# Reordering the tables so a small one comes last, accumulating its parts in PSUM, and reworking the closing sums and the input check

A Trainium2 kernel in raw Bass, reviewed for correctness before it was run.

## The reference

~~~python
import numpy as np
import jax
import jax.numpy as jnp
def _softmax(x, axis=-1):
    return jax.nn.softmax(x, axis=axis)
def _gelu(x):
    return jax.nn.gelu(x, approximate=True)
def _silu(x):
    return jax.nn.silu(x)
def _sigmoid(x):
    return jax.nn.sigmoid(x)
def _layernorm(x, axis=-1, eps=1e-05):
    m = jnp.mean(x, axis=axis, keepdims=True)
    v = jnp.var(x, axis=axis, keepdims=True)
    return (x - m) / jnp.sqrt(v + eps)
def _scatter_add(tgt, idx, src, axis=0):
    return tgt.at[idx].add(src)
def _segment_sum(src, seg, n):
    return jax.ops.segment_sum(src, seg, n)
kernel_name = 'mk_rec_standalone_d1_rec_r8_ec5f32'
def setup_inputs(seed: int=0):
    np.random.seed(seed)
    _w = jnp.asarray
    def _rec_inputs():
        import jax
        import jax.numpy as jnp
        _rk = jax.random.key(seed)
        r_x0 = jax.random.bernoulli(jax.random.fold_in(_rk, 1), 1e-05, (1024, 12500)).astype(jnp.float32)
        r_x1 = jax.random.bernoulli(jax.random.fold_in(_rk, 2), 2e-05, (1024, 6250)).astype(jnp.float32)
        r_x2 = jax.random.bernoulli(jax.random.fold_in(_rk, 3), 5e-05, (1024, 2500)).astype(jnp.float32)
        r_x3 = jax.random.bernoulli(jax.random.fold_in(_rk, 4), 0.0001, (1024, 1250)).astype(jnp.float32)
        r_x4 = jax.random.bernoulli(jax.random.fold_in(_rk, 5), 0.0002, (1024, 625)).astype(jnp.float32)
        r_x5 = jax.random.bernoulli(jax.random.fold_in(_rk, 6), 0.0005, (1024, 250)).astype(jnp.float32)
        r_x6 = jax.random.bernoulli(jax.random.fold_in(_rk, 7), 0.001, (1024, 1000)).astype(jnp.float32)
        r_x7 = jax.random.bernoulli(jax.random.fold_in(_rk, 8), 0.002, (1024, 500)).astype(jnp.float32)
        r_x8 = jax.random.bernoulli(jax.random.fold_in(_rk, 9), 0.005, (1024, 200)).astype(jnp.float32)
        r_x9 = jax.random.bernoulli(jax.random.fold_in(_rk, 10), 0.01, (1024, 100)).astype(jnp.float32)
        return (r_x0, r_x1, r_x2, r_x3, r_x4, r_x5, r_x6, r_x7, r_x8, r_x9)
    r_x0, r_x1, r_x2, r_x3, r_x4, r_x5, r_x6, r_x7, r_x8, r_x9 = _rec_inputs()
    def _L0_rec_setup():
        import jax, jax.numpy as jnp
        import numpy as np
        VOCABS = [12500, 6250, 2500, 1250, 625, 250, 1000, 500, 200, 100]
        BATCH = 1024
        EMB_DIM = 64
        key = jax.random.key(seed)
        inp = {}
        for i, v in enumerate(VOCABS):
            key, k_idx, k_w = jax.random.split(key, 3)
            idx = jax.random.randint(k_idx, (BATCH,), 0, v)
            inp[f'x{i}'] = jax.nn.one_hot(idx, v, dtype=jnp.float32)
            inp[f'w{i}'] = jax.random.normal(k_w, (v, EMB_DIM), dtype=jnp.float32) * 0.05
        return inp
    _L0_rec_all = _L0_rec_setup()
    _L0_rec_in = {k: v for k, v in _L0_rec_all.items() if k in ('w0', 'w1', 'w2', 'w3', 'w4', 'w5', 'w6', 'w7', 'w8', 'w9')}
    del _L0_rec_all
    return {'r_x0': r_x0, 'r_x1': r_x1, 'r_x2': r_x2, 'r_x3': r_x3, 'r_x4': r_x4, 'r_x5': r_x5, 'r_x6': r_x6, 'r_x7': r_x7, 'r_x8': r_x8, 'r_x9': r_x9, 'L0_rec_w0': _L0_rec_in['w0'], 'L0_rec_w1': _L0_rec_in['w1'], 'L0_rec_w2': _L0_rec_in['w2'], 'L0_rec_w3': _L0_rec_in['w3'], 'L0_rec_w4': _L0_rec_in['w4'], 'L0_rec_w5': _L0_rec_in['w5'], 'L0_rec_w6': _L0_rec_in['w6'], 'L0_rec_w7': _L0_rec_in['w7'], 'L0_rec_w8': _L0_rec_in['w8'], 'L0_rec_w9': _L0_rec_in['w9']}
def reference(r_x0, r_x1, r_x2, r_x3, r_x4, r_x5, r_x6, r_x7, r_x8, r_x9, L0_rec_w0, L0_rec_w1, L0_rec_w2, L0_rec_w3, L0_rec_w4, L0_rec_w5, L0_rec_w6, L0_rec_w7, L0_rec_w8, L0_rec_w9):
    import jax
    import jax.numpy as jnp
    def _L0_rec_ref(x0, x1, x2, x3, x4, x5, x6, x7, x8, x9, w0, w1, w2, w3, w4, w5, w6, w7, w8, w9):
        import jax, jax.numpy as jnp
        import numpy as np
        VOCABS = [12500, 6250, 2500, 1250, 625, 250, 1000, 500, 200, 100]
        BATCH = 1024
        EMB_DIM = 64
        xs = [x0, x1, x2, x3, x4, x5, x6, x7, x8, x9]
        ws = [w0, w1, w2, w3, w4, w5, w6, w7, w8, w9]
        embs = [jnp.dot(x, w) for x, w in zip(xs, ws)]
        emb_sum = embs[0]
        q_emb = jnp.dot(xs[0] ** 2, ws[0] ** 2)
        for i in range(1, len(xs)):
            emb_sum = emb_sum + embs[i]
            q_emb = q_emb + jnp.dot(xs[i] ** 2, ws[i] ** 2)
        fm_ans = 0.5 * (emb_sum ** 2 - q_emb)
        return jnp.concatenate([fm_ans] + embs, axis=-1)
    y = _L0_rec_ref(r_x0, r_x1, r_x2, r_x3, r_x4, r_x5, r_x6, r_x7, r_x8, r_x9, L0_rec_w0, L0_rec_w1, L0_rec_w2, L0_rec_w3, L0_rec_w4, L0_rec_w5, L0_rec_w6, L0_rec_w7, L0_rec_w8, L0_rec_w9)
    return y
_drawn_inputs = setup_inputs
def setup_inputs(seed=0):
    import zlib
    import numpy as np
    out = dict(_drawn_inputs(seed))
    spreads = {}
    factors = {}
    for name, (base, spread) in spreads.items():
        noise = np.random.default_rng([zlib.crc32(name.encode()), seed]).standard_normal(out[name].shape)
        drawn = base * np.exp(spread * noise) if base else spread * noise
        out[name] = jnp.asarray(drawn.astype(out[name].dtype))
    for name, factor in factors.items():
        out[name] = (out[name] * factor).astype(out[name].dtype)
    return out
~~~

## The kernel before

This version passed the check below.

~~~python
from contextlib import ExitStack
import concourse.bass as bass
from concourse import mybir
ALU = mybir.AluOpType
ACT = mybir.ActivationFunctionType
F32 = mybir.dt.float32
BF16 = mybir.dt.bfloat16
I32 = mybir.dt.int32
P = 128
D = 64
BATCH = 1024
NB = BATCH // P
PARTS = 6
PD = PARTS * D
VOCABS = [12500, 6250, 2500, 1250, 625, 250, 1000, 500, 200, 100]
NT = len(VOCABS)
TILES = [-(-v // P) for v in VOCABS]
FULL = [2, 2, 2, 2]
ORDER = [
    (8, [[1, 1]]),
    (6, [FULL]),
    (7, [[2, 2]]),
    (4, [[2, 2, 1]]),
    (0, [FULL] * 11 + [[2, 2, 1]] * 2),
    (9, [[1]]),
    (5, [[2]]),
    (1, [FULL] * 5 + [[2, 2], [2, 2, 1]]),
    (3, [[2, 2, 2], [2, 2]]),
    (2, [FULL, [2, 2, 2], [2, 2, 1, 1]]),
]
STEPS = [
    ("load", 8), ("load", 6), ("load", 7), ("load", 4), ("load", 0),
    ("head", 8), ("head", 6), ("stage", 8), ("head", 7), ("stage", 6), ("head", 4), ("stage", 7),
    ("head", 0), ("stage", 4), ("load", 9), ("load", 5), ("load", 1),
    ("rest", 0), ("load", 3), ("load", 2), ("head", 9), ("head", 5), ("head", 1), ("stage", 0), ("stage", 9), ("stage", 5),
    ("rest", 1), ("head", 3), ("stage", 1), ("rest", 3), ("head", 2), ("stage", 3), ("rest", 2),
]
IN_ROOM_OF_0 = (2, 3)
SLOTS = 2 * len(FULL)
CHUNK = max(FULL)
GROUP = sum(FULL)
NGROUPS = sum(len(groups) for _, groups in ORDER)
NCHUNKS = sum(len(g) for _, groups in ORDER for g in groups)
class Group:
    def __init__(self, table, chunk, tile, sizes):
        self.table, self.chunk, self.tile, self.sizes = table, chunk, tile, sizes
        self.tiles = sum(sizes)
        self.last = False
        self.split = self.buffer = self.free_after = None
class Table:
    def __init__(self, table, sizes, chunk):
        self.table, self.groups, tile = table, [], 0
        for s in sizes:
            self.groups.append(Group(table, chunk, tile, s))
            chunk, tile = chunk + len(s), tile + sum(s)
        assert tile == TILES[table]
        self.groups[-1].last = True
        self.end = chunk
        pairs = (sizes.count(FULL) - 1) // 2
        self.pairs = pairs if pairs > 1 else 0
        assert all(s == FULL for s in sizes[:1 + 2 * self.pairs]) or not self.pairs
        self.looped = self.groups[1:3] if self.pairs else []
        self.straight = self.groups[1 + 2 * self.pairs:]
def plan():
    tables, chunk = {}, 0
    for t, sizes in ORDER:
        tables[t] = Table(t, sizes, chunk)
        chunk = tables[t].end
    split, shared = 0, []
    for step, t in STEPS:
        if step not in ("head", "rest"):
            continue
        for group in tables[t].groups[:1] if step == "head" else tables[t].groups[1:]:
            group.split, split = split, split + 1
            if len(tables[t].groups) == 1:
                group.buffer = f"parts_of_{t}"
                continue
            group.buffer = f"parts{len(shared) % 2}"
            if group in tables[t].looped:
                group.free_after = group.chunk - len(group.sizes)
            elif len(shared) >= 2:
                group.free_after = shared[-2].chunk + len(shared[-2].sizes)
            shared.append(group)
    return tables
def rec_kernel(nc, xs, ws, out):
    tables = plan()
    w_first = {}
    total = 0
    for t, _ in ORDER:
        if t not in IN_ROOM_OF_0:
            w_first[t] = total
            total += TILES[t]
    at = w_first[0]
    for t in IN_ROOM_OF_0:
        w_first[t] = at
        at += TILES[t]
    assert at <= w_first[0] + TILES[0]
    x_dram = [x.rearrange("(p t) b -> p (t b)", p=P) for x in xs]
    w_dram = [w.rearrange("(p t) d -> p (t d)", p=P) for w in ws]
    with ExitStack() as ctx:
        def sb(name, shape, dt):
            return ctx.enter_context(nc.sbuf_tensor(name, shape, dt))
        def sem(name):
            return ctx.enter_context(nc.semaphore(name))
        sums = ctx.enter_context(nc.psum_tensor("sums", [P, NB, 512], F32))
        w_all = sb("w_all", [P, total * D], F32)
        x_ring = [sb(f"x_ring{s}", [P, CHUNK * BATCH], F32) for s in range(SLOTS)]
        parts = {f"parts{i}": sb(f"parts{i}", [P, GROUP, PD], BF16) for i in range(2)}
        for t, table in tables.items():
            if len(table.groups) == 1:
                name = table.groups[0].buffer
                parts[name] = sb(name, [P, TILES[t], PD], BF16)
        w_now = sb("w_now", [P, GROUP, D], F32)
        w_rest = sb("w_rest", [P, GROUP, D], F32)
        w_square = sb("w_square", [P, GROUP, D], F32)
        q_rest = sb("q_rest", [P, GROUP, D], F32)
        differs = [sb(f"differs{i}", [P, CHUNK * BATCH], mybir.dt.uint8) for i in range(2)]
        odd_counts = sb("odd_counts", [P, NCHUNKS], F32)
        odd_total = sb("odd_total", [P, 1], F32)
        odd_flag = sb("odd_flag", [1, 1], I32)
        ones = sb("ones", [P, 1], F32)
        zeros = sb("zeros", [P, P], BF16)
        stages = [sb(f"stage{i}", [P, NB, PD], F32) for i in range(2)]
        low_sum = sb("low_sum", [P, NB, D], F32)
        emb_sum = sb("emb_sum", [P, NB, D], F32)
        q_low = sb("q_low", [P, NB, D], F32)[:, :, :]
        q_total = sb("q_total", [P, NB, D], F32)
        q_last = sb("q_last", [P, NB, D], F32)
        out_sb = sb("out_sb", [P, NT + 1, NB, D], F32)
        w_landed = [sem(f"w_landed{t}") for t in range(NT)]
        x_landed = [sem(f"x_landed{s}") for s in range(SLOTS)]
        x_multiplied = sem("x_multiplied")
        x_checked = sem("x_checked")
        w_copied = sem("w_copied")
        w_high = sem("w_high")
        w_middle = sem("w_middle")
        w_rested = sem("w_rested")
        squared = sem("squared")
        q_high = sem("q_high")
        q_middle = sem("q_middle")
        q_rested = sem("q_rested")
        w_low = sem("w_low")
        parts_ready = sem("parts_ready")
        constants = sem("constants")
        bank_summed = sem("bank_summed")
        even_copied = sem("even_copied")
        odd_copied = sem("odd_copied")
        combined = sem("combined")
        fm_ready = sem("fm_ready")
        last_emb = sem("last_emb")
        last_q_copied = sem("last_q_copied")
        last_q_summed = sem("last_q_summed")
        q_chain = sem("q_chain")
        emb_added = sem("emb_added")
        q_added = sem("q_added")
        odd_ready = sem("odd_ready")
        odd_summed = sem("odd_summed")
        flag_ready = sem("flag_ready")
        stored = sem("stored")
        gx_landed = sem("gx_landed")
        gw_landed = sem("gw_landed")
        gx_ready = sem("gx_ready")
        g_multiplied = sem("g_multiplied")
        g_added = sem("g_added")
        g_chain = sem("g_chain")
        g_done = sem("g_done")
        block = ctx.enter_context(nc.Block())
        last_stage = stages[(NT - 1) % 2]
        lower, upper = slice(0, NB // 2), slice(NB // 2, NB)
        def run_head(eng, table, step):
            group = table.groups[0]
            step(group, 0, group.chunk, group.split)
        def run_rest(eng, table, step):
            if table.pairs:
                with eng.Fori(0, table.pairs) as i:
                    for group in table.looped:
                        step(group, i, group.chunk + SLOTS * i, group.split + 2 * i)
            for group in table.straight:
                step(group, 0, group.chunk, group.split)
        def wait_whole(eng, n, b):
            if b < NB - 1:
                eng.wait_ge(bank_summed, (NB - 1) * n + b + 1)
            else:
                eng.wait_ge(x_multiplied, tables[ORDER[n][0]].end)
        def w_tiles(group, i):
            at = (w_first[group.table] + group.tile + 2 * group.tiles * i) * D
            return w_all[:, bass.ds(at, group.tiles * D)].rearrange("p (t d) -> p t d", d=D)
        @block.sync
        def _(sp):
            def load(group, i, k, g):
                at = group.tile + 2 * group.tiles * i
                for c, n in enumerate(group.sizes):
                    slot = (group.chunk + c) % SLOTS
                    if group.chunk + c >= SLOTS:
                        sp.wait_ge(x_multiplied, k + (c + 1 - SLOTS))
                        sp.wait_ge(x_checked, k + (c + 1 - SLOTS))
                    sp.dma_start(x_ring[slot][:, 0:n * BATCH],
                                 x_dram[group.table][:, bass.ds(at * BATCH, n * BATCH)]
                                 ).then_inc(x_landed[slot], 16)
                    at = at + n
            for t, _ in ORDER:
                run_head(sp, tables[t], load)
                run_rest(sp, tables[t], load)
            sp.wait_ge(last_emb, 2)
            sp.dma_start(out[ORDER[-1][0] + 1], out_sb[:, ORDER[-1][0] + 1, :, :]).then_inc(stored, 16)
            sp.wait_ge(fm_ready, 1)
            sp.dma_start(out[0], out_sb[:, 0, :, :]).then_inc(stored, 16)
            sp.wait_ge(flag_ready, 1)
            odd = sp.value_load(odd_flag[0:1, 0:1], min_val=0, max_val=P * NCHUNKS * CHUNK * BATCH)
            sp.wait_ge(stored, 16 * (NT + 1))
            with sp.If(odd != 0):
                for t in range(NT):
                    base = sum(TILES[:t])
                    with sp.Fori(0, TILES[t]) as i:
                        sp.wait_ge(g_multiplied, base + i + 1)
                        sp.dma_start(x_ring[0][:, 0:BATCH],
                                     x_dram[t][:, bass.ds(i * BATCH, BATCH)]).then_inc(gx_landed, 16)
                        sp.dma_start(w_rest[:, 0, :], w_dram[t][:, bass.ds(i * D, D)]
                                     ).then_inc(gw_landed, 16)
                sp.wait_ge(g_done, 1)
                for t in range(NT + 1):
                    sp.dma_start(out[t], out_sb[:, t, :, :]).then_inc(stored, 16)
                sp.wait_ge(stored, 2 * 16 * (NT + 1))
        @block.scalar
        def _(act):
            def load(t):
                if t in IN_ROOM_OF_0:
                    act.wait_ge(w_copied, tables[0].groups[-1].split + 1)
                act.dma_start(w_all[:, w_first[t] * D:(w_first[t] + TILES[t]) * D],
                              w_dram[t]).then_inc(w_landed[t], 16)
            def split(group, i, k, g):
                part = parts[group.buffer][:, 0:group.tiles, :]
                if group.free_after is not None:
                    act.wait_ge(x_multiplied, k - (group.chunk - group.free_after))
                act.wait_ge(w_copied, g + 1)
                nc.scalar.activation(part[:, :, 0:D], w_now[:, 0:group.tiles, :], ACT.Copy).then_inc(w_high, 1)
                act.wait_ge(squared, g + 1)
                nc.scalar.activation(part[:, :, 3 * D:4 * D], w_square[:, 0:group.tiles, :],
                                     ACT.Copy).then_inc(q_high, 1)
                act.wait_ge(w_rested, g + 1)
                nc.scalar.activation(part[:, :, D:2 * D], w_rest[:, 0:group.tiles, :],
                                     ACT.Copy).then_inc(w_middle, 1)
                act.wait_ge(q_rested, g + 1)
                nc.scalar.activation(part[:, :, 4 * D:5 * D], q_rest[:, 0:group.tiles, :],
                                     ACT.Copy).then_inc(q_middle, 1)
            def store(n):
                t = ORDER[n][0]
                act.dma_start(out[t + 1], out_sb[:, t + 1, :, :]).then_inc(stored, 16)
            def to_stage(n):
                stage = stages[n % 2]
                if n >= 2:
                    act.wait_ge(emb_added, n - 1)
                    act.wait_ge(q_added, n - 1)
                    store(n - 2)
                for b in range(0, NB, 2):
                    wait_whole(act, n, b)
                    nc.scalar.activation(stage[:, b, :], sums[:, b, 0:PD], ACT.Copy
                                         ).then_inc(even_copied, 1)
            for step, t in STEPS:
                if step == "load":
                    load(t)
                elif step == "head":
                    run_head(act, tables[t], split)
                elif step == "rest":
                    run_rest(act, tables[t], split)
                else:
                    to_stage([u for u, _ in ORDER].index(t))
            for n in range(NT - 3, NT - 1):
                act.wait_ge(emb_added, n + 1)
                store(n)
            for step, banks in enumerate((upper, lower)):
                if step:
                    act.wait_ge(last_emb, 1)
                else:
                    wait_whole(act, NT - 1, NB - 1)
                nc.scalar.activation(last_stage[:, banks, 3 * D:], sums[:, banks, 3 * D:PD],
                                     ACT.Copy).then_inc(last_q_copied, 1)
            act.wait_ge(odd_summed, 1)
            nc.scalar.activation(odd_flag[0:1, 0:1], sums[0:1, NB - 1, PD:PD + 1], ACT.Copy
                                 ).then_inc(flag_ready, 1)
        @block.gpsimd
        def _(pool):
            def split(group, i, k, g):
                part = parts[group.buffer][:, 0:group.tiles, :]
                w = w_now[:, 0:group.tiles, :]
                rest, square = w_rest[:, 0:group.tiles, :], w_square[:, 0:group.tiles, :]
                qrest = q_rest[:, 0:group.tiles, :]
                if group.split:
                    pool.wait_ge(parts_ready, g)
                pool.wait_ge(w_landed[group.table], 16)
                nc.gpsimd.tensor_copy(w, w_tiles(group, i)).then_inc(w_copied, 1)
                pool.wait_ge(w_copied, g + 1)
                nc.gpsimd.tensor_tensor(square, w, w, ALU.mult).then_inc(squared, 1)
                pool.wait_ge(w_high, g + 1)
                nc.gpsimd.tensor_tensor(rest, w, part[:, :, 0:D], ALU.subtract).then_inc(w_rested, 1)
                pool.wait_ge(q_high, g + 1)
                nc.gpsimd.tensor_tensor(qrest, square, part[:, :, 3 * D:4 * D], ALU.subtract
                                        ).then_inc(q_rested, 1)
                pool.wait_ge(w_middle, g + 1)
                nc.gpsimd.tensor_tensor(part[:, :, 2 * D:3 * D], rest, part[:, :, D:2 * D],
                                        ALU.subtract).then_inc(w_low, 1)
                pool.wait_ge(q_middle, g + 1)
                nc.gpsimd.tensor_tensor(part[:, :, 5 * D:6 * D], qrest, part[:, :, 4 * D:5 * D],
                                        ALU.subtract).then_inc(parts_ready, 1)
            def combine_q(n):
                stage = stages[n % 2]
                pool.wait_ge(even_copied, NB // 2 * (n + 1))
                pool.wait_ge(odd_copied, NB // 2 * (n + 1))
                nc.gpsimd.tensor_tensor(q_low, stage[:, :, 4 * D:5 * D], stage[:, :, 5 * D:], ALU.add
                                        ).then_inc(q_chain, 1)
                pool.wait_ge(q_chain, 2 * n + 1)
                nc.gpsimd.tensor_tensor(q_last[:, :, :], q_low, stage[:, :, 3 * D:4 * D], ALU.add
                                        ).then_inc(q_chain, 1)
                pool.wait_ge(q_chain, 2 * n + 2)
                if n == 0:
                    pool.wait_ge(constants, 4)
                nc.gpsimd.tensor_tensor(q_total[:, :, :], q_total[:, :, :], q_last[:, :, :], ALU.add
                                        ).then_inc(q_added, 1)
                pool.wait_ge(q_added, n + 1)
            for step, t in STEPS:
                if step == "head":
                    run_head(pool, tables[t], split)
                elif step == "rest":
                    run_rest(pool, tables[t], split)
                elif step == "stage":
                    combine_q([u for u, _ in ORDER].index(t))
            for step, banks in enumerate((upper, lower)):
                q, part = q_last[:, banks, :], last_stage[:, banks, :]
                pool.wait_ge(last_q_copied, step + 1)
                nc.gpsimd.tensor_tensor(q, part[:, :, 4 * D:5 * D], part[:, :, 5 * D:], ALU.add
                                        ).then_inc(q_chain, 1)
                pool.wait_ge(q_chain, 2 * (NT - 1) + step + 1)
                nc.gpsimd.tensor_tensor(q, q, part[:, :, 3 * D:4 * D], ALU.add
                                        ).then_inc(last_q_summed, 1)
        @block.tensor
        def _(pe):
            def multiply(group, i, k, g):
                part = parts[group.buffer]
                pe.wait_ge(w_low, g + 1)
                pe.wait_ge(parts_ready, g + 1)
                tile = 0
                for c, n in enumerate(group.sizes):
                    slot = (group.chunk + c) % SLOTS
                    pe.wait_ge(x_landed[slot], 16 * ((group.chunk + c) // SLOTS + 1 + i))
                    x = x_ring[slot][:, :].bitcast(BF16).rearrange("p (t b h) -> p t b h", h=2, b=BATCH)
                    for t in range(n):
                        tile += 1
                        whole = group.last and tile == group.tiles
                        for b in range(NB):
                            last = nc.tensor.matmul(sums[:, b, 0:PD], x[:, t, b * P:(b + 1) * P, 1],
                                                    part[:, tile - 1, :], start=False, stop=False,
                                                    skip_group_check=True)
                            if whole and b < NB - 1:
                                last.then_inc(bank_summed, 1)
                    last.then_inc(x_multiplied, 1)
            pe.wait_ge(constants, 1)
            for n, (t, _) in enumerate(ORDER):
                for b in range(NB):
                    if n:
                        pe.wait_ge(odd_copied if b % 2 else even_copied,
                                   NB // 2 * (n - 1) + b // 2 + 1)
                    nc.tensor.matmul(sums[:, b, PD:PD + 1], zeros[:, :], zeros[:, 0:1],
                                     start=True, stop=True, skip_group_check=True)
                run_head(pe, tables[t], multiply)
                run_rest(pe, tables[t], multiply)
            pe.wait_ge(constants, 2)
            pe.wait_ge(last_q_copied, 1)
            pe.wait_ge(last_emb, 2)
            pe.wait_ge(odd_ready, 1)
            nc.tensor.matmul(sums[0:1, NB - 1, PD:PD + 1], odd_total[:, :], ones[:, :], start=True,
                             stop=True, skip_group_check=True).then_inc(odd_summed, 1)
            pe.wait_ge(flag_ready, 1)
            odd = pe.value_load(odd_flag[0:1, 0:1], min_val=0, max_val=P * NCHUNKS * CHUNK * BATCH)
            with pe.If(odd != 0):
                w_tile, wq_tile = w_rest[:, 0, :], w_square[:, 0, :]
                for t in range(NT):
                    base = sum(TILES[:t])
                    with pe.Fori(0, TILES[t]) as i:
                        pe.wait_ge(gx_landed, 16 * (base + i + 1))
                        pe.wait_ge(gw_landed, 16 * (base + i + 1))
                        pe.wait_ge(gx_ready, 2 * (base + i + 1))
                        for b in range(NB):
                            nc.tensor.matmul(sums[:, b, 0:D], x_ring[0][:, b * P:(b + 1) * P],
                                             w_tile, start=True, stop=True, skip_group_check=True)
                            last = nc.tensor.matmul(sums[:, b, D:2 * D], x_ring[1][:, b * P:(b + 1) * P],
                                                    wq_tile, start=False, stop=True,
                                                    skip_group_check=True)
                        last.then_inc(g_multiplied, 1)
        @block.vector
        def _(dve):
            nc.vector.memset(zeros[:, :], 0.0).then_inc(constants, 1)
            nc.vector.memset(ones[:, :], 1.0).then_inc(constants, 1)
            nc.vector.memset(emb_sum[:, :, :], 0.0).then_inc(constants, 1)
            nc.vector.memset(q_total[:, :, :], 0.0).then_inc(constants, 1)
            def check(group, i, k, g):
                for c, n in enumerate(group.sizes):
                    slot = (group.chunk + c) % SLOTS
                    dve.wait_ge(x_landed[slot], 16 * ((group.chunk + c) // SLOTS + 1 + i))
                    if group.chunk + c >= 2:
                        dve.wait_ge(x_checked, k + c - 1)
                    x = x_ring[slot][:, 0:n * BATCH]
                    nc.vector.scalar_tensor_tensor(out=differs[(group.chunk + c) % 2][:, 0:n * BATCH], in0=x, scalar=0.0,
                                                   in1=x, op0=ALU.is_gt, op1=ALU.not_equal,
                                                   accum_out=odd_counts[:, bass.ds(k + c, 1)]
                                                   ).then_inc(x_checked, 1)
            chain = [0]
            def link(ins, done):
                ins.then_inc(done, 1)
                chain[0] += 1
                dve.wait_ge(done, chain[0])
            def to_stage(n):
                if n >= 2:
                    dve.wait_ge(q_added, n - 1)
                for b in range(1, NB, 2):
                    wait_whole(dve, n, b)
                    nc.vector.tensor_copy(stages[n % 2][:, b, :], sums[:, b, 0:PD]
                                          ).then_inc(odd_copied, 1)
            def combine(n):
                t = ORDER[n][0]
                emb, stage = out_sb[:, t + 1, :, :], stages[n % 2]
                if n == 0:
                    dve.wait_ge(constants, 4)
                dve.wait_ge(even_copied, NB // 2 * (n + 1))
                dve.wait_ge(odd_copied, NB // 2 * (n + 1))
                link(nc.vector.tensor_tensor(low_sum[:, :, :], stage[:, :, D:2 * D],
                                             stage[:, :, 2 * D:3 * D], ALU.add), combined)
                link(nc.vector.tensor_tensor(emb, low_sum[:, :, :], stage[:, :, 0:D], ALU.add),
                     combined)
                nc.vector.tensor_tensor(emb_sum[:, :, :], emb_sum[:, :, :], emb, ALU.add
                                        ).then_inc(emb_added, 1)
                dve.wait_ge(emb_added, n + 1)
            waiting = []
            for n, (t, _) in enumerate(ORDER):
                run_head(dve, tables[t], check)
                run_rest(dve, tables[t], check)
                if n < NT - 1:
                    to_stage(n)
                    waiting.append(n)
                    if TILES[ORDER[n + 1][0]] > 2 or len(waiting) == 2:
                        while waiting:
                            combine(waiting.pop(0))
            dve.wait_ge(x_checked, NCHUNKS)
            nc.vector.tensor_reduce(odd_total[:, :], odd_counts[:, :], mybir.AxisListType.X,
                                    ALU.add).then_inc(odd_ready, 1)
            emb = out_sb[:, ORDER[-1][0] + 1, :, :]
            def over_parts(banks):
                nc.vector.tensor_reduce(
                    emb[:, banks, :], sums[:, banks, 0:3 * D].rearrange("p b (k d) -> p b d k", k=3),
                    mybir.AxisListType.X, ALU.add).then_inc(last_emb, 1)
            wait_whole(dve, NT - 1, NB // 2 - 1)
            over_parts(lower)
            dve.wait_ge(last_q_copied, 1)
            over_parts(upper)
            dve.wait_ge(last_emb, 2)
            fm = out_sb[:, 0, :, :]
            link(nc.vector.tensor_tensor(emb_sum[:, :, :], emb_sum[:, :, :], emb, ALU.add), combined)
            link(nc.vector.scalar_tensor_tensor(out=fm, in0=emb_sum[:, :, :], scalar=0.5,
                                                in1=emb_sum[:, :, :], op0=ALU.mult, op1=ALU.mult),
                 combined)
            dve.wait_ge(last_q_summed, 2)
            link(nc.vector.tensor_tensor(q_total[:, :, :], q_total[:, :, :], q_last[:, :, :],
                                         ALU.add), combined)
            nc.vector.scalar_tensor_tensor(out=fm, in0=q_total[:, :, :], scalar=-0.5, in1=fm,
                                           op0=ALU.mult, op1=ALU.add).then_inc(fm_ready, 1)
            dve.wait_ge(flag_ready, 1)
            odd = dve.value_load(odd_flag[0:1, 0:1], min_val=0, max_val=P * NCHUNKS * CHUNK * BATCH)
            with dve.If(odd != 0):
                steps = [0]
                def g_link(ins):
                    ins.then_inc(g_chain, 1)
                    steps[0] += 1
                    dve.wait_ge(g_chain, steps[0])
                q = q_total[:, :, :]
                dve.wait_ge(stored, 16 * (NT + 1))
                dve.wait_ge(x_multiplied, NCHUNKS)
                dve.wait_ge(parts_ready, NGROUPS)
                nc.vector.nop().then_inc(g_multiplied, 1)
                g_link(nc.vector.memset(q, 0.0))
                g_link(nc.vector.memset(emb_sum[:, :, :], 0.0))
                for t in range(NT):
                    base = sum(TILES[:t])
                    emb = out_sb[:, t + 1, :, :]
                    g_link(nc.vector.memset(emb, 0.0))
                    with dve.Fori(0, TILES[t]) as i:
                        dve.wait_ge(gx_landed, 16 * (base + i + 1))
                        dve.wait_ge(gw_landed, 16 * (base + i + 1))
                        w = w_rest[:, 0, :]
                        nc.vector.tensor_tensor(x_ring[1][:, 0:BATCH], x_ring[0][:, 0:BATCH],
                                                x_ring[0][:, 0:BATCH], ALU.mult).then_inc(gx_ready, 1)
                        nc.vector.tensor_tensor(w_square[:, 0, :], w, w, ALU.mult).then_inc(gx_ready, 1)
                        dve.wait_ge(g_multiplied, base + i + 2)
                        nc.vector.tensor_tensor(emb, emb, sums[:, :, 0:D], ALU.add)
                        nc.vector.tensor_tensor(q, q, sums[:, :, D:2 * D], ALU.add).then_inc(g_added, 1)
                        dve.wait_ge(g_added, base + i + 1)
                    g_link(nc.vector.tensor_tensor(emb_sum[:, :, :], emb_sum[:, :, :], emb, ALU.add))
                g_link(nc.vector.tensor_tensor(fm, emb_sum[:, :, :], emb_sum[:, :, :], ALU.mult))
                g_link(nc.vector.tensor_tensor(fm, fm, q, ALU.subtract))
                nc.vector.tensor_scalar(fm, fm, 0.5, None, ALU.mult).then_inc(g_done, 1)
def kernel(**inputs):
    import numpy as _np
    import concourse.bacc as _bacc
    from concourse.bass_utils import run_bass_kernel_spmd as _run
    nc = _bacc.Bacc("TRN2", target_bir_lowering=False, num_devices=1)
    arrays, xs, ws = {}, [], []
    for i, tiles in enumerate(TILES):
        x, w = _np.asarray(inputs[f"r_x{i}"]), _np.asarray(inputs[f"L0_rec_w{i}"])
        pad = ((0, tiles * P - VOCABS[i]), (0, 0))
        for name, a, aps in ((f"in_x{i}_dram", x.T, xs), (f"in_w{i}_dram", w, ws)):
            a = _np.ascontiguousarray(_np.pad(a, pad))
            arrays[name] = a
            aps.append(nc.dram_tensor(name, a.shape, F32, kind="ExternalInput").ap())
    out = nc.dram_tensor("out_0_dram", (NT + 1, P, NB, D), F32, kind="ExternalOutput").ap()
    rec_kernel(nc, xs, ws, out)
    r = _run(nc, [arrays], core_ids=[0])
    got = r.results[0]["out_0_dram"]
    return _np.ascontiguousarray(got.transpose(2, 1, 0, 3).reshape(BATCH, (NT + 1) * D))
~~~

## The change

The change shortens the kernel's tail by moving four-tile table 7 to the end. For that table the tensor engine adds the three bf16 parts directly in PSUM, so each bank ends with 64 finished embedding columns and 64 finished square columns, and the last staging copies and part sums disappear. The vector engine folds those columns into `emb_sum` and `q_total` half by half while the scalar engine copies the embedding out. The 0/1 check of the last two chunks moves behind the FM result, so it no longer delays that result.

~~~diff
--- before.py
+++ after.py
@@ -18,25 +18,29 @@
 FULL = [2, 2, 2, 2]
 ORDER = [
     (8, [[1, 1]]),
     (6, [FULL]),
-    (7, [[2, 2]]),
     (4, [[2, 2, 1]]),
     (0, [FULL] * 11 + [[2, 2, 1]] * 2),
     (9, [[1]]),
     (5, [[2]]),
     (1, [FULL] * 5 + [[2, 2], [2, 2, 1]]),
     (3, [[2, 2, 2], [2, 2]]),
-    (2, [FULL, [2, 2, 2], [2, 2, 1, 1]]),
+    (2, [FULL, [2, 2, 2], [2, 2, 2]]),
+    (7, [[2, 1, 1]]),
 ]
 STEPS = [
-    ("load", 8), ("load", 6), ("load", 7), ("load", 4), ("load", 0),
-    ("head", 8), ("head", 6), ("stage", 8), ("head", 7), ("stage", 6), ("head", 4), ("stage", 7),
-    ("head", 0), ("stage", 4), ("load", 9), ("load", 5), ("load", 1),
-    ("rest", 0), ("load", 3), ("load", 2), ("head", 9), ("head", 5), ("head", 1), ("stage", 0), ("stage", 9), ("stage", 5),
+    ("load", 8), ("load", 6), ("load", 4), ("load", 0),
+    ("head", 8), ("head", 6), ("stage", 8), ("head", 4), ("stage", 6), ("head", 0), ("stage", 4),
+    ("load", 9), ("load", 5), ("load", 1), ("rest", 0), ("load", 3), ("load", 2), ("load", 7),
+    ("head", 9), ("head", 5), ("head", 1), ("stage", 0), ("stage", 9), ("stage", 5),
     ("rest", 1), ("head", 3), ("stage", 1), ("rest", 3), ("head", 2), ("stage", 3), ("rest", 2),
+    ("head", 7), ("stage", 2),
 ]
 IN_ROOM_OF_0 = (2, 3)
+LAST = ORDER[-1][0]
+assert TILES[LAST] <= 4
+UNCHECKED = 2
 SLOTS = 2 * len(FULL)
 CHUNK = max(FULL)
 GROUP = sum(FULL)
 NGROUPS = sum(len(groups) for _, groups in ORDER)
@@ -147,10 +151,9 @@
         odd_copied = sem("odd_copied")
         combined = sem("combined")
         fm_ready = sem("fm_ready")
         last_emb = sem("last_emb")
-        last_q_copied = sem("last_q_copied")
-        last_q_summed = sem("last_q_summed")
+        half_read = sem("half_read")
         q_chain = sem("q_chain")
         emb_added = sem("emb_added")
         q_added = sem("q_added")
         odd_ready = sem("odd_ready")
@@ -164,9 +167,8 @@
         g_added = sem("g_added")
         g_chain = sem("g_chain")
         g_done = sem("g_done")
         block = ctx.enter_context(nc.Block())
-        last_stage = stages[(NT - 1) % 2]
         lower, upper = slice(0, NB // 2), slice(NB // 2, NB)
         def run_head(eng, table, step):
             group = table.groups[0]
             step(group, 0, group.chunk, group.split)
@@ -200,10 +202,8 @@
                     at = at + n
             for t, _ in ORDER:
                 run_head(sp, tables[t], load)
                 run_rest(sp, tables[t], load)
-            sp.wait_ge(last_emb, 2)
-            sp.dma_start(out[ORDER[-1][0] + 1], out_sb[:, ORDER[-1][0] + 1, :, :]).then_inc(stored, 16)
             sp.wait_ge(fm_ready, 1)
             sp.dma_start(out[0], out_sb[:, 0, :, :]).then_inc(stored, 16)
             sp.wait_ge(flag_ready, 1)
             odd = sp.value_load(odd_flag[0:1, 0:1], min_val=0, max_val=P * NCHUNKS * CHUNK * BATCH)
@@ -267,17 +267,16 @@
                     to_stage([u for u, _ in ORDER].index(t))
             for n in range(NT - 3, NT - 1):
                 act.wait_ge(emb_added, n + 1)
                 store(n)
-            for step, banks in enumerate((upper, lower)):
-                if step:
-                    act.wait_ge(last_emb, 1)
-                else:
-                    wait_whole(act, NT - 1, NB - 1)
-                nc.scalar.activation(last_stage[:, banks, 3 * D:], sums[:, banks, 3 * D:PD],
-                                     ACT.Copy).then_inc(last_q_copied, 1)
+            for step, banks in enumerate((lower, upper)):
+                act.wait_ge(half_read, step + 1)
+                nc.scalar.activation(out_sb[:, LAST + 1, banks, :], sums[:, banks, PD:PD + D], ACT.Copy
+                                     ).then_inc(last_emb, 1)
+            act.wait_ge(last_emb, 2)
+            store(NT - 1)
             act.wait_ge(odd_summed, 1)
-            nc.scalar.activation(odd_flag[0:1, 0:1], sums[0:1, NB - 1, PD:PD + 1], ACT.Copy
+            nc.scalar.activation(odd_flag[0:1, 0:1], sums[0:1, NB - 1, 0:1], ACT.Copy
                                  ).then_inc(flag_ready, 1)
         @block.gpsimd
         def _(pool):
             def split(group, i, k, g):
@@ -323,18 +322,20 @@
                 elif step == "rest":
                     run_rest(pool, tables[t], split)
                 elif step == "stage":
                     combine_q([u for u, _ in ORDER].index(t))
-            for step, banks in enumerate((upper, lower)):
-                q, part = q_last[:, banks, :], last_stage[:, banks, :]
-                pool.wait_ge(last_q_copied, step + 1)
-                nc.gpsimd.tensor_tensor(q, part[:, :, 4 * D:5 * D], part[:, :, 5 * D:], ALU.add
-                                        ).then_inc(q_chain, 1)
-                pool.wait_ge(q_chain, 2 * (NT - 1) + step + 1)
-                nc.gpsimd.tensor_tensor(q, q, part[:, :, 3 * D:4 * D], ALU.add
-                                        ).then_inc(last_q_summed, 1)
         @block.tensor
         def _(pe):
+            def products(bank, x, w, merged):
+                if not merged:
+                    return nc.tensor.matmul(sums[:, bank, 0:PD], x, w, start=False, stop=False,
+                                            skip_group_check=True)
+                for part in (2, 1, 0):
+                    last = nc.tensor.matmul(
+                        sums[:, bank, PD:PD + 2 * D].rearrange("p (m d) -> p m d", m=2), x,
+                        w.rearrange("p (m k d) -> p k m d", m=2, k=3)[:, part], start=False,
+                        stop=False, skip_group_check=True)
+                return last
             def multiply(group, i, k, g):
                 part = parts[group.buffer]
                 pe.wait_ge(w_low, g + 1)
                 pe.wait_ge(parts_ready, g + 1)
@@ -346,11 +347,10 @@
                     for t in range(n):
                         tile += 1
                         whole = group.last and tile == group.tiles
                         for b in range(NB):
-                            last = nc.tensor.matmul(sums[:, b, 0:PD], x[:, t, b * P:(b + 1) * P, 1],
-                                                    part[:, tile - 1, :], start=False, stop=False,
-                                                    skip_group_check=True)
+                            last = products(b, x[:, t, b * P:(b + 1) * P, 1], part[:, tile - 1, :],
+                                            merged=group.table == LAST)
                             if whole and b < NB - 1:
                                 last.then_inc(bank_summed, 1)
                     last.then_inc(x_multiplied, 1)
             pe.wait_ge(constants, 1)
@@ -363,12 +363,11 @@
                                      start=True, stop=True, skip_group_check=True)
                 run_head(pe, tables[t], multiply)
                 run_rest(pe, tables[t], multiply)
             pe.wait_ge(constants, 2)
-            pe.wait_ge(last_q_copied, 1)
             pe.wait_ge(last_emb, 2)
             pe.wait_ge(odd_ready, 1)
-            nc.tensor.matmul(sums[0:1, NB - 1, PD:PD + 1], odd_total[:, :], ones[:, :], start=True,
+            nc.tensor.matmul(sums[0:1, NB - 1, 0:1], odd_total[:, :], ones[:, :], start=True,
                              stop=True, skip_group_check=True).then_inc(odd_summed, 1)
             pe.wait_ge(flag_ready, 1)
             odd = pe.value_load(odd_flag[0:1, 0:1], min_val=0, max_val=P * NCHUNKS * CHUNK * BATCH)
             with pe.If(odd != 0):
@@ -391,24 +390,28 @@
             nc.vector.memset(zeros[:, :], 0.0).then_inc(constants, 1)
             nc.vector.memset(ones[:, :], 1.0).then_inc(constants, 1)
             nc.vector.memset(emb_sum[:, :, :], 0.0).then_inc(constants, 1)
             nc.vector.memset(q_total[:, :, :], 0.0).then_inc(constants, 1)
+            def check_chunk(group, i, k, c):
+                n, slot = group.sizes[c], (group.chunk + c) % SLOTS
+                dve.wait_ge(x_landed[slot], 16 * ((group.chunk + c) // SLOTS + 1 + i))
+                if group.chunk + c >= 2:
+                    dve.wait_ge(x_checked, k + c - 1)
+                x = x_ring[slot][:, 0:n * BATCH]
+                nc.vector.scalar_tensor_tensor(out=differs[(group.chunk + c) % 2][:, 0:n * BATCH],
+                                               in0=x, scalar=0.0, in1=x, op0=ALU.is_gt,
+                                               op1=ALU.not_equal,
+                                               accum_out=odd_counts[:, bass.ds(k + c, 1)]
+                                               ).then_inc(x_checked, 1)
             def check(group, i, k, g):
-                for c, n in enumerate(group.sizes):
-                    slot = (group.chunk + c) % SLOTS
-                    dve.wait_ge(x_landed[slot], 16 * ((group.chunk + c) // SLOTS + 1 + i))
-                    if group.chunk + c >= 2:
-                        dve.wait_ge(x_checked, k + c - 1)
-                    x = x_ring[slot][:, 0:n * BATCH]
-                    nc.vector.scalar_tensor_tensor(out=differs[(group.chunk + c) % 2][:, 0:n * BATCH], in0=x, scalar=0.0,
-                                                   in1=x, op0=ALU.is_gt, op1=ALU.not_equal,
-                                                   accum_out=odd_counts[:, bass.ds(k + c, 1)]
-                                                   ).then_inc(x_checked, 1)
-            chain = [0]
+                for c in range(len(group.sizes)):
+                    if group.chunk + c < NCHUNKS - UNCHECKED:
+                        check_chunk(group, i, k, c)
+            links = {}
             def link(ins, done):
                 ins.then_inc(done, 1)
-                chain[0] += 1
-                dve.wait_ge(done, chain[0])
+                links[done] = links.get(done, 0) + 1
+                dve.wait_ge(done, links[done])
             def to_stage(n):
                 if n >= 2:
                     dve.wait_ge(q_added, n - 1)
                 for b in range(1, NB, 2):
@@ -438,31 +441,27 @@
                     waiting.append(n)
                     if TILES[ORDER[n + 1][0]] > 2 or len(waiting) == 2:
                         while waiting:
                             combine(waiting.pop(0))
+            dve.wait_ge(q_added, NT - 1)
+            for banks in (lower, upper):
+                wait_whole(dve, NT - 1, banks.stop - 1)
+                nc.vector.tensor_tensor(emb_sum[:, banks, :], sums[:, banks, PD:PD + D],
+                                        emb_sum[:, banks, :], ALU.add)
+                link(nc.vector.tensor_tensor(q_total[:, banks, :], sums[:, banks, PD + D:PD + 2 * D],
+                                             q_total[:, banks, :], ALU.add), half_read)
+            fm = out_sb[:, 0, :, :]
+            link(nc.vector.scalar_tensor_tensor(out=fm, in0=emb_sum[:, :, :], scalar=0.5,
+                                                in1=emb_sum[:, :, :], op0=ALU.mult, op1=ALU.mult),
+                 combined)
+            nc.vector.scalar_tensor_tensor(out=fm, in0=q_total[:, :, :], scalar=-0.5, in1=fm,
+                                           op0=ALU.mult, op1=ALU.add).then_inc(fm_ready, 1)
+            final = tables[LAST].groups[-1]
+            for c in range(len(final.sizes) - UNCHECKED, len(final.sizes)):
+                check_chunk(final, 0, final.chunk, c)
             dve.wait_ge(x_checked, NCHUNKS)
             nc.vector.tensor_reduce(odd_total[:, :], odd_counts[:, :], mybir.AxisListType.X,
                                     ALU.add).then_inc(odd_ready, 1)
-            emb = out_sb[:, ORDER[-1][0] + 1, :, :]
-            def over_parts(banks):
-                nc.vector.tensor_reduce(
-                    emb[:, banks, :], sums[:, banks, 0:3 * D].rearrange("p b (k d) -> p b d k", k=3),
-                    mybir.AxisListType.X, ALU.add).then_inc(last_emb, 1)
-            wait_whole(dve, NT - 1, NB // 2 - 1)
-            over_parts(lower)
-            dve.wait_ge(last_q_copied, 1)
-            over_parts(upper)
-            dve.wait_ge(last_emb, 2)
-            fm = out_sb[:, 0, :, :]
-            link(nc.vector.tensor_tensor(emb_sum[:, :, :], emb_sum[:, :, :], emb, ALU.add), combined)
-            link(nc.vector.scalar_tensor_tensor(out=fm, in0=emb_sum[:, :, :], scalar=0.5,
-                                                in1=emb_sum[:, :, :], op0=ALU.mult, op1=ALU.mult),
-                 combined)
-            dve.wait_ge(last_q_summed, 2)
-            link(nc.vector.tensor_tensor(q_total[:, :, :], q_total[:, :, :], q_last[:, :, :],
-                                         ALU.add), combined)
-            nc.vector.scalar_tensor_tensor(out=fm, in0=q_total[:, :, :], scalar=-0.5, in1=fm,
-                                           op0=ALU.mult, op1=ALU.add).then_inc(fm_ready, 1)
             dve.wait_ge(flag_ready, 1)
             odd = dve.value_load(odd_flag[0:1, 0:1], min_val=0, max_val=P * NCHUNKS * CHUNK * BATCH)
             with dve.If(odd != 0):
                 steps = [0]
~~~

## The check

The check is the build for the chip, then a run in the instruction-level simulator with its race detector on. The run must end, and the outputs must be finite and agree with the reference within bounds. The ways it can end:

A. it passes
B. a data race: two accesses to the same memory (SBUF, PSUM or DRAM) that nothing orders, a PSUM bank conflict among them
C. a semaphore race: a wait that different increments can meet, or an increment or clear that is not ordered with a wait and can change what the wait sees
D. deadlock or hang: instructions wait on each other for ever, whether the build finds the cycle, the simulator stops, or the run times out
E. NaN or inf turns up in an output or on the way
F. wrong values: finite, but they differ from the reference by more than the check allows
G. a read of memory that was never written or still holds another tile's data, or an access out of bounds
H. the build refuses the kernel: no space, an operand or instruction that the hardware rules do not allow, or a check of the builder such as low-precision accumulation
I. the chip stops the program with an error

## The review, before the run

**Plan and counts.** The tables now take chunks 8: 0–1, 6: 2–5, 4: 6–8, 0: 9–58, 9: 59, 5: 60, 1: 61–85, 3: 86–90, 2: 91–100, 7: 101–103. `NCHUNKS` stays 104. The tile sums match: 8+6+6=20 for table 2 and 2+1+1=4 for table 7. Splits run 0–30 in `STEPS`, the same order in which PE consumes them. Nine stages remain, n=0..8. The same tables own private parts buffers, so SBUF use does not change.

**Step order, looking for a cycle.** ACT and Pool both follow `STEPS`.
- Head 2 needs `x_multiplied` ≥ 89, so PE must be inside table 3. That needs stage 1 copied, and stage 1 precedes head 2.
- The last group of rest 2 needs 95, which needs stage 3 copied; stage 3 precedes it.
- Head 7 has its own buffer and waits on no product.
- Stage 2 (n=8) needs `emb_added` and `q_added` ≥ 7, both produced earlier.
- DVE combines 3 and 4 together after `to_stage(4)`. ACT needs `emb_added` ≥ 4 only at n=5. No cycle.

**PSUM written bits.** For table 7 the `zeros` matmul with `start=True` at column `PD` clears the whole bank and leaves 0 in column 384. The merged products write 384–511, ending exactly at the bank boundary. Column 384 accumulates onto 0; the others are overwritten first and then accumulated. This is the behaviour the PSUM page of the Trainium skill states, and the earlier version relied on it for columns 0–383.

**Operand layout.** A part row is high, middle, low of w, then of w². `"p (m k d) -> p k m d"` followed by `[:, part]` gives [128, 2, 64], matching the output view. `then_inc` sits on the third product of each bank.

**Bank conflicts in the tail.** DVE reads banks 0–3 after `bank_summed` ≥ 7·9+4 = 67, while PE writes only banks 4–7. It reads banks 4–7 after `x_multiplied` ≥ 104. ACT reads each half after `half_read` 1 or 2, so the two readers never share a bank. The flag matmul into bank 7 waits `last_emb` ≥ 2, which follows both readers.

**Closing sums.** `dve.wait_ge(q_added, NT - 1)` covers Pool's ninth update of `q_total`. `combine(8)` ends with a wait for `emb_added` 9. Each `tensor_tensor` has one PSUM input. `links` counts per semaphore: `combined` reaches 18 from nine combines and 19 with `fm`; `half_read` reaches 2.

**Least trusted place.** The `emb_sum` additions in the two-half loop carry no increment. The following `q_total` addition increments `half_read`, and DVE waits for it before `fm` reads `emb_sum`. This rests on in-order completion within VectorE, whose queue is strict FIFO. PE already relies on the same pattern, with one increment for many matmuls.

**Deferred check.** Chunk 101 is checked in the loop. Chunks 102 and 103 wait `x_checked` ≥ 101 and ≥ 102, which frees the matching `differs` buffer. Their ring slots 6 and 7 are not reloaded in the normal path. The last load needs only 96 checks, so SP cannot stall. The reduction waits for all 104.

**Stores.** ACT stores n=0..6 inside `to_stage`, then 7, 8 and 9. SP stores row 0. That makes 11 increments of 16, as `16 * (NT + 1)` expects. ACT waits for its own `last_emb` ≥ 2 before the last store.

**Names and builder.** No use of `last_stage`, `last_q_copied` or `last_q_summed` remains. A semaphore handle as a dictionary key and a three-dimensional matmul operand are small builder risks.

**Numerics.** The three parts add in fp32, low first; x is 0 or 1, so x² = x. The odd-value fallback is built but not taken.

Chances: A 86%, B 5%, C 1%, D 2%, E 0.5%, F 1.5%, G 0.5%, H 3%, I 0.5%.
Forecast: A.

## The result

The version passed the check.

## An earlier try

An earlier version of this change read memory that it had not written, or went out of bounds:

~~~text
RuntimeError: Attempt to read data for sbuf tensor odd_total (id: 30) accessed memory that's uninitialized
~~~

From that version to this one:

~~~diff
--- before.py
+++ after.py
@@ -365,6 +365,7 @@
                 run_rest(pe, tables[t], multiply)
             pe.wait_ge(constants, 2)
             pe.wait_ge(last_emb, 2)
+            pe.wait_ge(odd_ready, 1)
             nc.tensor.matmul(sums[0:1, NB - 1, 0:1], odd_total[:, :], ones[:, :], start=True,
                              stop=True, skip_group_check=True).then_inc(odd_summed, 1)
             pe.wait_ge(flag_ready, 1)
~~~

## Why

**Flag matmul and `odd_total`.** The earlier try decides this place. It differed by one line, `pe.wait_ge(odd_ready, 1)`, and stopped with "accessed memory that's uninitialized" on `odd_total`.

- Before the change, `last_emb` was incremented by the vector engine in `over_parts`. That stood after the `tensor_reduce` that writes `odd_total`, so `last_emb` at 2 also implied that the reduction had been issued first.
- Now `last_emb` is incremented by the scalar engine's copies, whose own wait is for `half_read`; no wait ahead of them on that engine covers the reduction. After its second `half_read`, the vector engine still has to issue two `scalar_tensor_tensor` instructions for `fm`, the checks of chunks 102 and 103, and then the reduction.
- So `last_emb` no longer says anything about `odd_total`. The increment `.then_inc(odd_ready, 1)` on the reduction and PE's wait for it are the only order left.

**Written bits of the last table.** For each bank, `nc.tensor.matmul(sums[:, b, PD:PD + 1], zeros[:, :], zeros[:, 0:1], start=True, ...)` clears the bank's bits and leaves 0 in column 384. The merged products run with `start=False` over columns 384 to 511. The first product of the first tile adds onto 0 in column 384 and overwrites the rest; the other eleven products of the four tiles add. A `start=True` on every product would have kept only the last product of the last tile. That variant was not run.

**Readers and writers of the banks.** The vector engine reads banks 0–3 after `bank_summed` reaches 7·9+4 = 67, which is bank 3's last product. It reads banks 4–7 after `x_multiplied` reaches 104. The scalar engine copies each half after `act.wait_ge(half_read, step + 1)`, when the vector engine has finished with that half. The flag matmul into bank 7 waits for `last_emb` at 2, so both readers are done.

**Semaphore counts in `link`.** The old helper kept one counter, `chain[0]`, for every semaphore. The nine `combine` calls bring it to 18, so the first `half_read` link would have waited for 19. Only two `half_read` increments exist, and the vector engine would have waited for ever. The dictionary `links` counts per semaphore: `half_read` waits for 1 and 2, and `combined` ends at 19. The old counter in this place was not run.

**`q_total` between two engines.** Pool adds into `q_total` in nine stages, the ninth from the new `("stage", 2)`. The vector engine waits with `dve.wait_ge(q_added, NT - 1)` before its own additions. Without that wait the two engines would update the same bytes unordered; this was not run.

**`emb_sum` without an increment.** The addition into `emb_sum` signals nothing. The `q_total` addition after it does, and the vector engine waits for that before `fm` reads `emb_sum`. The race detector raised nothing here.

**Deferred check.** Chunks 102 and 103 sit in slots 6 and 7, which no later load refills. Their waits on `x_checked` are 101 and 102, and the reduction waits for 104. The last load needs 96 checks, so the deferral cannot stall it.

**Not settled.** The inputs are all 0 or 1, so the branch under `odd != 0` was not run with a nonzero flag. Apart from the `odd_ready` line, no version with a single wait removed was run.

## On a chip

The merged accumulation rests on the written bits behaving as the Trainium skill's PSUM page measures them on trn2, and the tail rests on the waits in the code keeping two engines off one bank. Neither the time the new tail saves nor the fallback branch is shown by any run here.

## The review in hindsight

The forecast was right. Working out the counts for `bank_summed`, `half_read`, `links` and the stores closed most of the tail.

There is one real gap. For the flag matmul the review says only that it "waits `last_emb` ≥ 2, which follows both readers", which covers the bank it writes. It never says what orders the matmul's operand `odd_total`; it stops at "The reduction waits for all 104". The line that closes this is `pe.wait_ge(odd_ready, 1)`, and the earlier try shows that leaving it out fails at exactly this place.

The review gave letter G 0.5%, which fits this version, because the wait is there. It named the `emb_sum` additions as the least trusted place. The moved reduction together with `last_emb` passing from the vector engine to the scalar engine deserved a check of its own.

## What to carry to other kernels

When a semaphore's increment moves to another engine, or a producer moves later in its engine's stream, list every waiter of that semaphore and ask which other buffers the old position ordered by accident. Check an instruction's operands as well as its output bank: here a wait that protected the PSUM bank did nothing for the SBUF operand. When a helper that counts waits starts to serve a second semaphore, give each semaphore its own count.
